# A change to a kernel

A Trainium2 kernel in Tile for eight cores. Each change is traced through the code before it is run; then its result is given, and at the end why.

## The inputs

From the reference program:

~~~python
kernel_name = 'mk_perceiver_d1_seqx_r2_034023'
~~~

The reference program's inputs, by name, type and shape, before any split over the cores:

~~~text
x: bfloat16 [32, 32, 512]
ctx_1024: bfloat16 [32, 257, 512]
L0_xattn_Wq: bfloat16 [512, 512]
L0_xattn_bq: bfloat16 [512]
L0_xattn_Wk: bfloat16 [512, 512]
L0_xattn_bk: bfloat16 [512]
L0_xattn_Wv: bfloat16 [512, 512]
L0_xattn_bv: bfloat16 [512]
L0_xattn_Wo: bfloat16 [512, 512]
L0_xattn_bo: bfloat16 [512]
L0_attn_Wqkv: bfloat16 [512, 512]
L0_attn_temp: bfloat16 [16, 1]
L0_attn_Wout: bfloat16 [512, 512]
L0_attn_bout: bfloat16 [512]
L0_ffn_q_w: bfloat16 [1024, 512]
L0_ffn_k_w: bfloat16 [1024, 512]
L0_ffn_v_w: bfloat16 [64, 512, 128]
L0_ffn_o_w: bfloat16 [64, 128, 512]
L0_ffn_sel_v_w: bfloat16 [64, 512]
L0_ffn_sel_o_w: bfloat16 [64, 512]
L0_ffn_route_scale: bfloat16 [1]
~~~

## The kernel

This version passes the check below.

~~~python
from concourse import mybir
F32 = mybir.dt.float32
BF = mybir.dt.bfloat16
I32 = mybir.dt.int32
ALU = mybir.AluOpType
ACTF = mybir.ActivationFunctionType
AX = mybir.AxisListType
ENG = mybir.EngineType
def input_shard_spec():
    b = ("core_a", "core_b", "hbm")
    return {"x": (b, None, None), "ctx_1024": (b, None, None)}
def kernel(tc, ins, outs):
    nc = tc.nc
    x, ctx = ins["x"], ins["ctx_1024"]
    out = outs[0]
    with (
        tc.sbuf_pool(name="sb", bufs=1) as sb,
        tc.sbuf_pool(name="wk", bufs=1) as wk,
        tc.sbuf_pool(name="w2p", bufs=3) as w2p,
        tc.sbuf_pool(name="big", bufs=24) as big,
        tc.psum_pool(name="pX", bufs=1) as pX,
        tc.psum_pool(name="pY", bufs=1) as pY,
        tc.manual_schedule(engines={ENG.PE, ENG.DVE, ENG.Activation, ENG.Pool, ENG.SP}),
    ):
        x_sb = sb.tile([128, 512], BF, name="x_sb")
        c_sb = sb.tile([128, 512], BF, name="c_sb")
        bq4 = sb.tile([4, 128], BF, name="bq4")
        rows = sb.tile([1, 3, 512], BF, name="rows")
        tr_r = sb.tile([1, 17], BF, name="tr_r")
        def load_c(eng, b):
            eng.dma_start(out=c_sb[32 * b : 32 * b + 32, :], in_=ctx[b, 0:32, :])
        nc.sync.dma_start(out=x_sb[:], in_=x[:, :, :].rearrange("b t d -> (b t) d"))
        load_c(nc.scalar, 1)
        load_c(nc.scalar, 2)
        load_c(nc.gpsimd, 3)
        load_c(nc.sync, 0)
        nc.scalar.dma_start(out=bq4[:], in_=ins["L0_xattn_bq"][:].rearrange("(c p) -> c p", p=128))
        nc.scalar.dma_start(out=rows[:, 0, :], in_=ins["L0_xattn_bv"][:].rearrange("(a o) -> a o", a=1))
        nc.scalar.preload_act_table_set("natural_log_exp_and_others")
        wts = {}
        def load(key, n=4, pc=False):
            ts = []
            for g in range(n // 4):
                t = big.tile([128, 4, 512], BF, name="bigw")
                if pc:
                    nc.sync.dma_start(out=t[:].rearrange("p (a c) o -> p a c o", a=2),
                                      in_=ins[key][:, :].rearrange("(a p c) o -> p a c o", a=2, c=2))
                else:
                    nc.sync.dma_start(out=t[:], in_=ins[key][:, :].rearrange("(c p) o -> p c o", p=128)[:, 4 * g : 4 * g + 4, :])
                ts.append(t)
            wts[key] = ts[0] if n == 4 else ts
        load("L0_xattn_Wk", pc=True)
        load("L0_xattn_Wq", pc=True)
        load("L0_xattn_Wv", pc=True)
        load("L0_attn_Wqkv")
        load("L0_xattn_Wo")
        load("L0_attn_Wout")
        selw = sb.tile([128, 512], BF, name="selw")
        nc.sync.dma_start(out=selw[0:64, :], in_=ins["L0_ffn_sel_v_w"][:, :])
        nc.sync.dma_start(out=selw[64:128, :], in_=ins["L0_ffn_sel_o_w"][:, :])
        load("L0_ffn_q_w", 8)
        load("L0_ffn_k_w", 8)
        vw, ow = ins["L0_ffn_v_w"], ins["L0_ffn_o_w"]
        vts, ots = [], []
        for h in range(16):
            t = big.tile([128, 4, 4, 128], BF, name="bigw")
            nc.sync.dma_start(out=t[:].rearrange("p e (a c) q -> p (e a) (c q)", a=2),
                              in_=vw[4 * h : 4 * h + 4].rearrange("e (a p c) q -> p (e a) (c q)", a=2, c=2))
            vts.append(t)
        for half in range(2):
            for h in range(8):
                t = big.tile([128, 8, 256], BF, name="bigw")
                nc.sync.dma_start(out=t[:], in_=ow[8 * h : 8 * h + 8, :, 256 * half : 256 * half + 256].rearrange("e p d -> p e d"))
                ots.append(t)
        ident = sb.tile([128, 132], BF, name="ident")
        idn = ident[:, 0:128]
        bones = ident[:, 128:132]
        eps = sb.tile([128, 1], F32, name="eps")
        zw = sb.tile([128, 512], BF, name="zw")
        mask = sb.tile([128, 32], BF, name="mask")
        ones_r = sb.tile([1, 128], BF, name="ones_r")
        hsel = sb.tile([128, 4], F32, name="hsel")
        ordi = sb.tile([128, 8], I32, name="ordi")
        nc.vector.memset(zw[:], 0.0)
        nc.vector.memset(idn, 1.0)
        nc.vector.memset(eps[:], 1e-5)
        nc.vector.memset(mask[:], 0.0)
        nc.vector.memset(ones_r[:], 1.0)
        nc.gpsimd.affine_select(out=idn, in_=idn, compare_op=ALU.is_equal, fill=0.0, base=0,
                                pattern=[[-1, 128]], channel_multiplier=1)
        for b in range(4):
            nc.gpsimd.affine_select(out=mask[32 * b : 32 * b + 32, :], in_=mask[32 * b : 32 * b + 32, :],
                                    compare_op=ALU.is_ge, fill=-1e30, base=0, pattern=[[-1, 32]], channel_multiplier=1)
        nc.gpsimd.dma_start(out=rows[:, 1, :], in_=ins["L0_xattn_bo"][:].rearrange("(a o) -> a o", a=1))
        nc.gpsimd.dma_start(out=tr_r[:, 0:16], in_=ins["L0_attn_temp"][:, :].rearrange("h a -> a h"))
        nc.gpsimd.dma_start(out=tr_r[:, 16:17], in_=ins["L0_ffn_route_scale"][:].rearrange("(a o) -> a o", a=1))
        nc.gpsimd.dma_start(out=rows[:, 2, :], in_=ins["L0_attn_bout"][:].rearrange("(a o) -> a o", a=1))
        nc.gpsimd.memset(bones, 0.0)
        nc.gpsimd.memset(hsel[:], 0.0)
        for b in range(4):
            nc.gpsimd.memset(ident[32 * b : 32 * b + 32, 128 + b : 129 + b], 1.0)
            nc.gpsimd.memset(hsel[32 * b : 32 * b + 32, b : b + 1], 1.0)
        for e in range(8):
            nc.gpsimd.memset(ordi[:, e : e + 1], e)
        resA = pX.tile([128, 512], F32, name="resA")
        resB = pY.tile([128, 512], F32, name="resB")
        res = [resA[:, 0:256], resB[:, 0:256]]
        spin_t = [resB]
        def spin(n):
            for _ in range(n):
                nc.tensor.matmul(spin_t[0][:], lhsT=zw[:, 0:128], rhs=zw[:], start=True, stop=True)
        def copy(eng, o, i):
            if eng == "v":
                nc.vector.tensor_copy(o, i)
            else:
                nc.scalar.copy(o, i)
        def mm4(o, ls, rs, start=True, stop=True, skip=False):
            for c in range(4):
                nc.tensor.matmul(o, lhsT=ls(c), rhs=rs(c), start=start and c == 0, stop=stop and c == 3,
                                 skip_group_check=skip)
        def halves(t):
            return [t[:, 0:256], t[:, 256:512]]
        def chunk(t, i):
            return t.rearrange("o (a p c) -> o a c p", a=2, c=2)[:, i // 2, i % 2, :]
        class LN:
            def __init__(self, srcs):
                self.srcs = srcs
                st = wk.tile([128, 2, 6], F32, name="st")
                for a in range(2):
                    nc.vector.bn_stats(out=st[:, a, :], in_=srcs[a])
                self.mv = wk.tile([128, 2], F32, name="mv")
                nc.vector.bn_aggr(out=self.mv[:], in_=st[:])
                self.nm = wk.tile([128, 1], F32, name="nmean")
                nc.vector.tensor_scalar(self.nm[:], self.mv[:, 0:1], -1.0, None, ALU.mult)
                lv = wk.tile([128, 1], F32, name="lv")
                nc.scalar.activation(lv[:], self.mv[:, 1:2], ACTF.Ln, bias=eps[:])
                self.rs = wk.tile([128, 1], F32, name="rstd")
                nc.scalar.activation(self.rs[:], lv[:], ACTF.Exp, scale=-0.5)
                self.h = [wk.tile([128, 256], BF, name=f"ln{a}") for a in range(2)]
            def norm(self):
                nb = wk.tile([128, 1], F32, name="nb")
                nc.scalar.activation(nb[:], self.nm[:], ACTF.Copy, scale=self.rs[:])
                nc.scalar.activation(self.h[1][:], self.srcs[1], ACTF.Identity, scale=self.rs[:], bias=nb[:])
                nc.vector.tensor_scalar(self.h[0][:], self.srcs[0], self.mv[:, 0:1], self.rs[:], ALU.subtract, ALU.mult)
            def to(self, dst, pv4):
                for a in range(2):
                    for c in range(2):
                        nc.tensor.transpose(pv4[:, 2 * a + c, :], self.h[a][:].rearrange("t (p c) -> t c p", c=2)[:, c, :], idn)
                nc.vector.tensor_copy(dst[:], pv4)
        with tc.psum_pool(name="pt", bufs=2) as pt:
            def transposes(dst, srcs, eng):
                p = pt.tile([128, 8, 128], BF, name="tp")
                n = len(srcs)
                for i, s in enumerate(srcs):
                    nc.tensor.transpose(p[:, i, :], s, idn)
                pv = p[:, 0:n, :]
                if len(dst.shape) == 4:
                    pv = pv.rearrange("p (a b) t -> p a b t", a=2)
                copy(eng, dst, pv)
            selT = sb.tile([128, 4, 128], BF, name="selT")
            qkT = [sb.tile([128, 4, 8, 128], BF, name=f"qkT{j}") for j in range(2)]
            wqkvT = sb.tile([128, 4, 512], BF, name="wqkvT")
            woutT = sb.tile([128, 4, 512], BF, name="woutT")
            wq_n, wo_n = wts["L0_attn_Wqkv"], wts["L0_attn_Wout"]
            todo = []
            for c in (0, 2):
                todo.append((wqkvT[:, c : c + 2, :].rearrange("p c (a b) -> p (c a) b", a=4),
                             [chunk(wq_n[:, ob, :], cc) for cc in (c, c + 1) for ob in range(4)]))
            for c in (0, 2):
                todo.append((woutT[:, c : c + 2, :].rearrange("p c (a b) -> p (c a) b", a=4),
                             [wo_n[:, ob, 128 * cc : 128 * cc + 128] for cc in (c, c + 1) for ob in range(4)]))
            todo.append((selT[:], [chunk(selw[:], c) for c in range(4)]))
            for j, key in enumerate(("L0_ffn_q_w", "L0_ffn_k_w")):
                for g in range(2):
                    for c in (0, 2):
                        todo.append((qkT[j][:, c : c + 2, 4 * g : 4 * g + 4, :],
                                     [chunk(wts[key][g][:, i, :], cc) for cc in (c, c + 1) for i in range(4)]))
            def fill(engs):
                for e in engs:
                    transposes(*todo.pop(0), e)
            with tc.psum_pool(name="ps1", bufs=1) as ps1:
                s1 = ps1.tile([128, 4, 512], F32, name="s1")
                Wk, Wv, Wq = (wts["L0_xattn_" + n] for n in ("Wk", "Wv", "Wq"))
                spin(6)
                ln1 = LN(halves(x_sb))
                cT = sb.tile([128, 4, 128], BF, name="cT")
                transposes(cT[:], [chunk(c_sb[:], c) for c in range(4)], "v")
                ln1.norm()
                spin(2)
                def premask(r):
                    nc.tensor.matmul(s1[:, r, 0:128].rearrange("t (c k) -> t c k", c=4), lhsT=idn,
                                     rhs=mask[:].unsqueeze(1).broadcast_to([128, 4, 32]), start=True, stop=True)
                h1T = sb.tile([128, 4, 128], BF, name="h1T")
                kT = sb.tile([128, 4, 128], BF, name="kT")
                for co in range(4):
                    mm4(s1[:, 0, 128 * co : 128 * co + 128], lambda c: Wk[:, c, 128 * co : 128 * co + 128], lambda c: cT[:, c, :])
                nc.scalar.copy(kT[:], s1[:, 0, :])
                ln1.to(h1T, pt.tile([128, 8, 128], BF, name="tp")[:, 0:4, :])
                nc.tensor.matmul(resA[:].rearrange("p (c t) -> p c t", c=4), lhsT=bq4[:],
                                 rhs=ident[0:4, 0:4].unsqueeze(2).broadcast_to([4, 4, 128]), start=True, stop=True)
                premask(1)
                premask(2)
                premask(3)
                spin(1)
                for co in range(4):
                    cs = slice(128 * co, 128 * co + 128)
                    mm4(resA[:, cs], lambda c: Wq[:, c, cs], lambda c: h1T[:, c, :], start=False, skip=True)
                premask(0)
                qT = sb.tile([128, 4, 128], BF, name="qT")
                nc.scalar.copy(qT[:], resA[:])
                spin(1)
                for c in range(4):
                    for b in range(4):
                        for r in range(4):
                            nc.tensor.matmul(s1[32 * b : 32 * b + 32, r, 32 * c : 32 * c + 32],
                                             lhsT=qT[32 * r : 32 * r + 32, c, 32 * b : 32 * b + 32],
                                             rhs=kT[32 * r : 32 * r + 32, c, 32 * b : 32 * b + 32], start=False, stop=True,
                                             tile_position=(32 * r, 32 * b), skip_group_check=True)
                lg = s1[:, :, 0:128].rearrange("t r (c k) -> t r c k", c=4)
                sh = [128, 2, 4, 32]
                mx = wk.tile([128, 4, 4], F32, name="mx")
                df = wk.tile([128, 4, 4, 32], F32, name="df")
                ex = sb.tile([128, 4, 4, 32], BF, name="ex1")
                at = sb.tile([128, 4, 4, 32], BF, name="at1")
                exT = sb.tile([128, 4, 4, 32], BF, name="exT")
                sm = wk.tile([128, 4, 4], F32, name="sm1")
                rc = wk.tile([128, 4, 4], F32, name="rc1")
                S = [slice(0, 2), slice(2, 4)]
                nc.tensor.matmul(resA[:], lhsT=ones_r[:], rhs=rows[:, 0, :], start=True, stop=False)
                mm4(resA[:], lambda c: cT[:, c, :], lambda c: Wv[:, c, :], start=False)
                v_sb = sb.tile([128, 512], BF, name="v_sb")
                for s in S:
                    nc.vector.tensor_reduce(mx[:, s, :], lg[:, s], AX.X, ALU.max)
                for s in S:
                    nc.vector.tensor_tensor(df[:, s], lg[:, s], mx[:, s, :].unsqueeze(3).broadcast_to(sh), ALU.subtract)
                    nc.scalar.activation(ex[:, s], df[:, s], ACTF.Exp, scale=32 ** -0.5)
                nc.scalar.copy(v_sb[:], resA[:])
                fill("a")
                spin(2)
                tbp = pt.tile([128, 8, 128], BF, name="tp")[:].rearrange("p a b -> p (a b)").bitcast(F32)[:, 0:17]
                nc.tensor.matmul(tbp, lhsT=ones_r[:], rhs=tr_r[:], start=True, stop=True)
                trb = sb.tile([128, 17], F32, name="trb")
                nc.scalar.copy(trb[:], tbp)
                hselt = sb.tile([128, 4, 4], F32, name="hselt")
                nc.gpsimd.tensor_tensor(hselt[:], trb[:, 0:16].rearrange("p (c h) -> p c h", c=4),
                                        hsel[:].unsqueeze(1).broadcast_to([128, 4, 4]), ALU.mult)
                for a in range(2):
                    nc.tensor.matmul(res[a], lhsT=ones_r[:], rhs=rows[:, 1, 256 * a : 256 * a + 256], start=True, stop=False)
                    nc.tensor.matmul(res[a], lhsT=idn, rhs=halves(x_sb)[a], start=False, stop=False)
                fill("a")
                def half_sum(s):
                    nc.vector.tensor_reduce(sm[:, s, :], ex[:, s], AX.X, ALU.add)
                    nc.vector.reciprocal(rc[:, s, :], sm[:, s, :])
                def half_norm(s):
                    nc.vector.tensor_tensor(at[:, s], ex[:, s], rc[:, s, :].unsqueeze(3).broadcast_to(sh), ALU.mult)
                def half_tr(s):
                    nc.vector.transpose(exT[:, s].rearrange("p r c q -> p (r c q)"), at[:, s].rearrange("p r c k -> p (r c k)"))
                half_sum(S[0])
                half_norm(S[0])
                half_sum(S[1])
                half_tr(S[0])
                half_norm(S[1])
                half_tr(S[1])
                for r in range(4):
                    for c in range(4):
                        for b in range(4):
                            h = 4 * c + r
                            nc.tensor.matmul(s1[32 * r : 32 * r + 32, b, 128 + 32 * c : 160 + 32 * c],
                                             lhsT=v_sb[32 * b : 32 * b + 32, 32 * h : 32 * h + 32],
                                             rhs=exT[32 * b : 32 * b + 32, r, c, :], start=True, stop=True,
                                             tile_position=(32 * b, 32 * r), skip_group_check=True)
                oT = sb.tile([128, 4, 128], BF, name="oT")
                avv = s1[:, :, 128:256].rearrange("p b (c q) -> p c b q", c=4)
                oTv = oT[:].rearrange("p c (b q) -> p c b q", b=4)
                nc.scalar.copy(oTv[:, :, 2:4], avv[:, :, 2:4])
                nc.vector.tensor_copy(oTv[:, :, 0:2], avv[:, :, 0:2])
                fill("va")
                Wo = wts["L0_xattn_Wo"]
                for a in range(2):
                    mm4(res[a], lambda c: oT[:, c, :], lambda c: Wo[:, c, 256 * a : 256 * a + 256], start=False)
            with tc.psum_pool(name="pm", bufs=3, reuse_waits="tile") as pm, tc.psum_pool(name="ph", bufs=1, reuse_waits="tile") as ph:
                def ph_tile(spinning):
                    t = ph.tile([128, 512], F32, name="hT")
                    spin_t[0] = t
                    return t[:] if spinning else t[:].bitcast(BF)[:, 0:512].rearrange("p (i t) -> p i t", i=4)
                ph_tile(True)
                ln2 = LN(res)
                fill("v")
                spin(2)
                ln2.norm()
                fill("va")
                h2T = sb.tile([128, 4, 128], BF, name="h2T")
                ln2.to(h2T, ph_tile(False))
                ph_tile(True)
                wnat = pm.tile([128, 512], F32, name="mm")
                mm4(wnat[:], lambda c: h2T[:, c, :], lambda c: wqkvT[:, c, :])
                w2n = sb.tile([128, 512], BF, name="w2n")
                nc.scalar.activation(w2n[:], wnat[:], ACTF.Square)
                wp = pm.tile([128, 4, 128], F32, name="mm")
                smp = pm.tile([128, 512], F32, name="mm")
                ssp = smp[:, 0:16]
                for co in range(4):
                    if co == 3:
                        for c in range(4):
                            nc.tensor.matmul(ssp[:, 4 * c : 4 * c + 4], lhsT=w2n[:, 128 * c : 128 * c + 128], rhs=bones, start=True, stop=True)
                    mm4(wp[:, co, :], lambda c: wqkvT[:, c, 128 * co : 128 * co + 128], lambda c: h2T[:, c, :])
                w2T = sb.tile([128, 4, 128], BF, name="w2T")
                nc.scalar.activation(w2T[:], wp[:], ACTF.Square)
                wpc = wk.tile([128, 4, 128], BF, name="wpc")
                nc.scalar.copy(wpc[:], wp[:])
                l2p = smp[:, 16:32]
                ssm = wk.tile([128, 16], F32, name="ssm")
                nc.vector.tensor_scalar(ssm[:], ssp, 1e-24, None, ALU.max)
                rn = wk.tile([128, 16], F32, name="rn")
                nc.vector.reciprocal(rn[:], ssm[:])
                R = wk.tile([128, 16, 4], BF, name="R")
                nc.vector.tensor_tensor(R[:].rearrange("p (c b) h -> p c b h", c=4),
                                        rn[:].rearrange("p (c b) -> p c b", c=4).unsqueeze(3).broadcast_to([128, 4, 4, 4]),
                                        hselt[:].unsqueeze(2).broadcast_to([128, 4, 4, 4]), ALU.mult)
                spin(4)
                for c in range(4):
                    for b in range(4):
                        nc.tensor.matmul(l2p[32 * b : 32 * b + 32, 4 * c : 4 * c + 4], lhsT=w2T[:, c, 32 * b : 32 * b + 32],
                                         rhs=R[:, 4 * c + b, :], start=True, stop=True, skip_group_check=True)
                nm = wk.tile([128, 1], F32, name="nm")
                nc.vector.tensor_reduce(nm[:], l2p, AX.X, ALU.max, negate=True)
                e2 = wk.tile([128, 16], F32, name="e2")
                s2 = wk.tile([128, 1], F32, name="s2")
                nc.scalar.activation(e2[:], l2p, ACTF.Exp, bias=nm[:], accum_out=s2[:])
                e2r = sb.tile([128, 16, 32], BF, name="e2r")
                for g in range(2):
                    gs = slice(8 * g, 8 * g + 8)
                    nc.scalar.activation(e2r[:, gs, :], l2p[:, gs].unsqueeze(2).broadcast_to([128, 8, 32]), ACTF.Exp, bias=nm[:])
                r2 = wk.tile([128, 1], F32, name="r2")
                nc.vector.reciprocal(r2[:], s2[:])
                idr = wk.tile([128, 132], BF, name="idr")
                nc.vector.tensor_scalar(idr[:], ident[:], r2[:], None, ALU.mult)
                Pib = wk.tile([128, 16, 4], BF, name="Pib")
                nc.vector.tensor_tensor(Pib[:], e2[:].unsqueeze(2).broadcast_to([128, 16, 4]),
                                        idr[:, 128:132].unsqueeze(1).broadcast_to([128, 16, 4]), ALU.mult)
                fill("a")
                spin(3)
                pib = pm.tile([128, 4, 128], F32, name="mm")
                sd = smp[:, 64:80]
                dd = smp[:, 80:96]
                for c in range(4):
                    lw = e2r[:, 4 * c : 4 * c + 4, :].rearrange("t h d -> t (h d)")
                    nc.tensor.matmul(sd[:, 4 * c : 4 * c + 4], lhsT=lw, rhs=idr[:, 128:132], start=True, stop=True)
                    nc.tensor.matmul(pib[:, c, :], lhsT=lw, rhs=idr[:, 0:128], start=True, stop=True)
                for c in range(4):
                    for r in range(4):
                        h = 4 * c + r
                        nc.tensor.matmul(dd[32 * r : 32 * r + 32, 4 * c : 4 * c + 4], lhsT=w2n[:, 32 * h : 32 * h + 32],
                                         rhs=Pib[:, h, :], start=True, stop=True, tile_position=(0, 32 * r), skip_group_check=True)
                for a in range(2):
                    nc.tensor.matmul(res[a], lhsT=ones_r[:], rhs=rows[:, 2, 256 * a : 256 * a + 256], start=False, stop=False, skip_group_check=True)
                fill("a")
                spin(4)
                u = wk.tile([128, 4, 128], BF, name="u")
                se = wk.tile([128, 16], F32, name="se")
                den = wk.tile([128, 16], F32, name="den")
                rden = wk.tile([128, 16], F32, name="rden")
                coef = wk.tile([128, 16], F32, name="coef")
                o2T = sb.tile([128, 4, 128], BF, name="o2T")
                def u_half(g):
                    s = slice(2 * g, 2 * g + 2)
                    nc.vector.tensor_tensor(u[:, s, :], pib[:, s, :], wpc[:, s, :], ALU.mult)
                def o2_half(g):
                    nc.vector.tensor_tensor(o2T[:, 2 * g : 2 * g + 2, :].rearrange("p c (b n) -> p (c b) n", b=4),
                                            u[:, 2 * g : 2 * g + 2, :].rearrange("p c (b n) -> p (c b) n", b=4),
                                            coef[:, 8 * g : 8 * g + 8].unsqueeze(2).broadcast_to([128, 8, 32]), ALU.mult)
                nc.vector.tensor_scalar(se[:], sd, 1e-8, None, ALU.add)
                nc.vector.tensor_tensor(den[:], dd, se[:], ALU.add)
                u_half(0)
                nc.vector.reciprocal(rden[:], den[:])
                u_half(1)
                nc.vector.scalar_tensor_tensor(coef[:], se[:], -1.0, rden[:], ALU.mult, ALU.mult)
                o2_half(0)
                o2_half(1)
                for g in range(2):
                    for a in range(2):
                        for c in (2 * g, 2 * g + 1):
                            nc.tensor.matmul(res[a], lhsT=o2T[:, c, :], rhs=woutT[:, c, 256 * a : 256 * a + 256],
                                             start=False, stop=c == 3, skip_group_check=True)
                ln3 = LN(res)
                fill("v")
                spin(2)
                ln3.norm()
                fill("va")
                h3T = sb.tile([128, 4, 128], BF, name="h3T")
                ln3.to(h3T, ph_tile(False))
                zp = pm.tile([128, 16, 8], F32, name="mm")
                mm4(zp[:], lambda c: h3T[:, c, :], lambda c: selT[:, c, :])
                ez = wk.tile([128, 16, 8], F32, name="ez")
                nc.scalar.activation(ez[:], zp[:], ACTF.Exp, scale=-1.0)
                gate = sb.tile([128, 16, 8], F32, name="gate")
                a_ = wk.tile([128, 16, 8], F32, name="ra")
                nc.vector.tensor_scalar(a_[:], ez[:], 2.4e17, 1.0, ALU.min, ALU.add)
                la = wk.tile([128, 16, 8], F32, name="rla")
                nc.scalar.activation(la[:], a_[:], ACTF.Ln)
                sg = wk.tile([128, 16, 8], F32, name="rsg")
                nc.scalar.activation(sg[:], la[:], ACTF.Exp, scale=-1.0)
                def route(j):
                    s = slice(8 * j, 8 * j + 8)
                    sh = [128, 8, 8]
                    def tl(nm, shape=sh, dt=F32):
                        return wk.tile(shape, dt, name=f"{nm}{j}")
                    def bc(t):
                        return t[:].unsqueeze(2).broadcast_to(sh)
                    key = tl("rkey")
                    nc.vector.tensor_scalar(key[:].bitcast(I32), a_[:, s, :].bitcast(I32), -8, None, ALU.bitwise_and)
                    yield
                    nc.vector.tensor_tensor(key[:].bitcast(I32), key[:].bitcast(I32),
                                            ordi[:].unsqueeze(1).broadcast_to(sh), ALU.bitwise_or)
                    yield
                    m1, m2 = tl("rm1", [128, 8]), tl("rm2", [128, 8])
                    f1, f2 = tl("rf1"), tl("rf2")
                    nc.vector.tensor_reduce(m1[:], key[:], AX.X, ALU.min)
                    yield
                    nc.vector.tensor_tensor(f1[:], key[:], bc(m1), ALU.is_equal)
                    yield
                    k2 = tl("rk2")
                    nc.vector.scalar_tensor_tensor(k2[:], f1[:], 1e30, key[:], ALU.mult, ALU.add)
                    yield
                    nc.vector.tensor_reduce(m2[:], k2[:], AX.X, ALU.min)
                    yield
                    nc.vector.tensor_tensor(f2[:], key[:], bc(m2), ALU.is_le)
                    sm_, pm_, q_ = tl("rsm", [128, 8]), tl("rpm", [128, 8]), tl("rq", [128, 8])
                    nc.vector.tensor_tensor(sm_[:], m1[:], m2[:], ALU.add)
                    yield
                    nc.vector.tensor_tensor(pm_[:], m1[:], m2[:], ALU.mult)
                    G = tl("rG")
                    nc.vector.tensor_tensor(G[:], f2[:], sg[:, s, :], ALU.mult)
                    yield
                    nc.vector.scalar_tensor_tensor(sm_[:], pm_[:], 1e-9, sm_[:], ALU.mult, ALU.max)
                    yield
                    nc.vector.reciprocal(q_[:], sm_[:])
                    yield
                    nc.vector.scalar_tensor_tensor(q_[:], q_[:], trb[:, 16:17], pm_[:], ALU.mult, ALU.mult)
                    yield
                    nc.vector.tensor_tensor(gate[:, s, :], G[:], bc(q_), ALU.mult)
                    yield
                for _ in zip(route(0), route(1)):
                    pass
                x2h = sb.tile([128, 256], F32, name="x2h")
                nc.scalar.copy(x2h[:], res[1])
                qkh = [sb.tile([128, 8, 128], BF, name=f"qk{j}") for j in range(2)]
                def proj(j, g):
                    p = pm.tile([128, 4, 128], F32, name="mm")
                    for i in range(4):
                        mm4(p[:, i, :], lambda c: qkT[j][:, c, 4 * g + i, :], lambda c: h3T[:, c, :])
                    copy("a", qkh[j][:, 4 * g : 4 * g + 4, :], p[:])
                for j in range(2):
                    for g in range(2):
                        proj(j, g)
                        fill("a"[: len(todo)])
                assert not todo
        with (
            tc.psum_pool(name="pc", bufs=1, reuse_waits="tile") as pc,
            tc.psum_pool(name="pv", bufs=2, reuse_waits="tile") as pv,
        ):
            vg = sb.tile([128, 8, 128], BF, name="vg")
            nv = [0]
            vb3 = pY.tile([128, 512], F32, name="resB")
            def v_head(h, then=None, mid=None):
                acc = w2p.tile([128, 4, 128], F32, name="vacc")
                for g in range(2):
                    p = vb3 if nv[0] % 3 == 2 else pv.tile([128, 512], F32, name="vps")
                    nv[0] += 1
                    mm4(p[:], lambda c: h3T[:, c, :], lambda c: vts[2 * h + g][:, :, c, :])
                    if g == 0 and then:
                        then()
                    if g == 1 and mid:
                        mid()
                    for i in range(4):
                        e = 4 * g + i
                        gsc = gate[:, h, e : e + 1]
                        src = p[:, 128 * i : 128 * i + 128]
                        slot = (0, 1, 0, 1, 2, 3, 0, 1)[e]
                        dst = acc[:, slot, :]
                        if e in (0, 4, 5):
                            nc.scalar.activation(dst, src, ACTF.Copy, scale=gsc)
                        elif e == 1:
                            nc.vector.tensor_scalar(dst, src, gsc, None, ALU.mult)
                        else:
                            nc.vector.scalar_tensor_tensor(dst, src, gsc, dst, ALU.mult, ALU.add)
                nc.gpsimd.tensor_tensor(acc[:, 0:2, :], acc[:, 0:2, :], acc[:, 2:4, :], ALU.add)
                nc.gpsimd.tensor_tensor(vg[:, h, :], acc[:, 0, :], acc[:, 1, :], ALU.add)
            GA = sb.tile([128, 8, 8, 32], BF, name="GA")
            GT = sb.tile([128, 8, 8, 32], BF, name="GT")
            gobc = sb.tile([128, 8, 8, 4, 32], BF, name="gobc")
            def ga(h):
                nc.vector.tensor_tensor(GA[:, h, :, :], ex3[:, h, :].unsqueeze(1).broadcast_to([128, 8, 32]),
                                        gp[:, h, :].unsqueeze(2).broadcast_to([128, 8, 32]), ALU.mult)
            def gt(g):
                s = slice(2 * g, 2 * g + 2)
                nc.vector.transpose(GT[:, s].rearrange("p h e k -> p (h e k)"), GA[:, s].rearrange("p h e k -> p (h e k)"))
            def ctx_pair(g, engs):
                ps = [pc.tile([128, 2, 256], F32, name=f"cx{b}") for b in range(4)]
                for i in range(2):
                    h = 2 * g + i
                    for b in range(4):
                        nc.tensor.matmul(ps[b][:, i, :], lhsT=vg[32 * b : 32 * b + 32, h, :],
                                         rhs=GT[32 * b : 32 * b + 32, h].rearrange("p e q -> p (e q)"),
                                         start=True, stop=True, tile_position=(32 * b, 0), skip_group_check=True)
                for b in range(4):
                    copy(engs[b], gobc[:, 2 * g : 2 * g + 2, :, b, :].rearrange("p h e q -> p (h e) q"),
                         ps[b][:].rearrange("p h (e q) -> p (h e) q", e=8))
            lg3 = pc.tile([128, 2, 256], F32, name="cx0")[:, 0, :].rearrange("t (h k) -> t h k", h=8)
            def logits3():
                for h in range(8):
                    for b in range(4):
                        nc.tensor.matmul(lg3[32 * b : 32 * b + 32, h, :], lhsT=qkh[0][:, h, 32 * b : 32 * b + 32],
                                         rhs=qkh[1][:, h, 32 * b : 32 * b + 32], start=True, stop=True, skip_group_check=True)
            ex3 = wk.tile([128, 8, 32], BF, name="ex3")
            def softmax3():
                mx3 = wk.tile([128, 8], F32, name="mx3")
                nc.vector.tensor_reduce(mx3[:], lg3, AX.X, ALU.max)
                df3 = wk.tile([128, 8, 32], F32, name="df3")
                nc.vector.tensor_tensor(df3[:], lg3, mx3[:].unsqueeze(2).broadcast_to([128, 8, 32]), ALU.subtract)
                nc.scalar.activation(ex3[:], df3[:], ACTF.Exp, scale=128 ** -0.5)
            v_head(0, logits3, softmax3)
            v_head(1)
            sm3 = wk.tile([128, 8], F32, name="sm3")
            nc.vector.tensor_reduce(sm3[:], ex3[:], AX.X, ALU.add)
            rc3 = wk.tile([128, 8], F32, name="rc3")
            nc.vector.reciprocal(rc3[:], sm3[:])
            gp = wk.tile([128, 8, 8], BF, name="gp")
            nc.vector.tensor_tensor(gp[:], gate[:, 8:16, :], rc3[:].unsqueeze(2).broadcast_to([128, 8, 8]), ALU.mult)
            v_head(2)
            ga(0)
            ga(1)
            v_head(3)
            gt(0)
            v_head(4)
            ctx_pair(0, "avaa")
            ga(2)
            ga(3)
            v_head(5)
            gt(1)
            v_head(6)
            ctx_pair(1, "avaa")
            ga(4)
            ga(5)
            v_head(7)
            gt(2)
            ga(6)
            ga(7)
            gt(3)
            cuts = [(0, 256), (256, 512)]
            every = [sb.tile([128, 8, b - a], BF, name=f"every{a}") for a, b in cuts]
            mine = [sb.tile([128, b - a], BF, name=f"mine{a}") for a, b in cuts]
            accs = [res[0], vb3[:, 0:256]]
            def o_head(j, h):
                a, b = cuts[j]
                for e in range(8):
                    nc.tensor.matmul(accs[j], lhsT=gobc[:, h, e].rearrange("p b q -> p (b q)"), rhs=ots[8 * j + h][:, e, :],
                                     start=j > 0 and h == 0 and e == 0, stop=h == 7 and e == 7, skip_group_check=True)
            def publish(j):
                a, b = cuts[j]
                if j == 0:
                    nc.vector.tensor_copy(mine[j][:], accs[j])
                else:
                    nc.vector.tensor_tensor(mine[j][:], accs[j], x2h[:], ALU.add)
                with tc.collective(replica_groups=[list(range(8))], shared_outs=[every[j][:]], sems=1) as cc:
                    (recv,) = cc.sems
                    inc = cc.remote_dma_broadcast_einops(every[j][:], mine[j][:], remote_sem=recv, repeat="R p f -> S p R f")
                    cc.wait_inc(recv, inc, acquire=[every[j][:]])
                nc.sync.dma_start(out=out[:, :, a:b].rearrange("(r b) t d -> (b t) r d", r=8), in_=every[j][:])
            o_head(0, 0)
            o_head(0, 1)
            ctx_pair(2, "avaa")
            o_head(0, 2)
            o_head(0, 3)
            ctx_pair(3, "avav")
            for h in range(4, 8):
                o_head(0, h)
            publish(0)
            for h in range(8):
                o_head(1, h)
            publish(1)
~~~

## The check

Each version is built for the chip and then run in the instruction-level simulator with its race detector on. The run must end, and the outputs must be finite and agree with the reference within bounds. A version can fail by a data race, a semaphore race, a deadlock, NaN or inf, wrong values, a read of memory that it has not written, or a refusal by the build. The simulator fills memory that was never written with NaN and refuses most reads of bytes that still belong to an earlier tile. Tile gives a tile its slot at its first write; tiles of one tag take their slots in the order in which the code first writes them, while other ready work may be reordered; a deadlock over slots is found when the kernel is built. The race detector takes semaphore waits and drains, with what follows from them, as order. Queue order serves between TensorE's matmuls and transposes, except in the row-tile case below; on another engine it does not order a compute instruction's write after an earlier compute instruction's read, whatever the distance. It also counts as data races, when nothing orders them, two engines on one PSUM bank and 32-partition quadrant, reads included; two matmuls from different row tiles of one tiling mode into one bank and quadrant; and two Pool instructions in which different Q7 cores both read or both write the same 16 partitions, the cores being counted from each operand's start partition. A wait on an engine's compute instruction covers its earlier compute instructions. Most reads of SBUF or PSUM bytes last written under another tensor's name are refused, padding included.

## Change 1, to the kernel above

~~~diff
--- before.py
+++ after.py
@@ -27,13 +27,9 @@
         bq4 = sb.tile([4, 128], BF, name="bq4")
         rows = sb.tile([1, 3, 512], BF, name="rows")
         tr_r = sb.tile([1, 17], BF, name="tr_r")
-        def load_c(eng, b):
+        nc.sync.dma_start(out=x_sb[:], in_=x[:, :, :].rearrange("b t d -> (b t) d"))
+        for b, eng in enumerate((nc.scalar, nc.scalar, nc.gpsimd, nc.gpsimd)):
             eng.dma_start(out=c_sb[32 * b : 32 * b + 32, :], in_=ctx[b, 0:32, :])
-        nc.sync.dma_start(out=x_sb[:], in_=x[:, :, :].rearrange("b t d -> (b t) d"))
-        load_c(nc.scalar, 1)
-        load_c(nc.scalar, 2)
-        load_c(nc.gpsimd, 3)
-        load_c(nc.sync, 0)
         nc.scalar.dma_start(out=bq4[:], in_=ins["L0_xattn_bq"][:].rearrange("(c p) -> c p", p=128))
         nc.scalar.dma_start(out=rows[:, 0, :], in_=ins["L0_xattn_bv"][:].rearrange("(a o) -> a o", a=1))
         nc.scalar.preload_act_table_set("natural_log_exp_and_others")
@@ -75,6 +71,8 @@
         ident = sb.tile([128, 132], BF, name="ident")
         idn = ident[:, 0:128]
         bones = ident[:, 128:132]
+        ones32 = sb.tile([128, 32], BF, name="ones32")
+        nc.gpsimd.memset(ones32[:], 1.0)
         eps = sb.tile([128, 1], F32, name="eps")
         zw = sb.tile([128, 512], BF, name="zw")
         mask = sb.tile([128, 32], BF, name="mask")
@@ -179,29 +177,27 @@
                 for e in engs:
                     transposes(*todo.pop(0), e)
             with tc.psum_pool(name="ps1", bufs=1) as ps1:
-                s1 = ps1.tile([128, 4, 512], F32, name="s1")
+                s1 = [ps1.tile([128, 2, 512], F32, name=f"s1{i}") for i in range(2)]
                 Wk, Wv, Wq = (wts["L0_xattn_" + n] for n in ("Wk", "Wv", "Wq"))
                 spin(6)
                 ln1 = LN(halves(x_sb))
                 cT = sb.tile([128, 4, 128], BF, name="cT")
                 transposes(cT[:], [chunk(c_sb[:], c) for c in range(4)], "v")
                 ln1.norm()
-                spin(2)
                 def premask(r):
-                    nc.tensor.matmul(s1[:, r, 0:128].rearrange("t (c k) -> t c k", c=4), lhsT=idn,
+                    nc.tensor.matmul(s1[r // 2][:, r % 2, 0:128].rearrange("t (c k) -> t c k", c=4), lhsT=idn,
                                      rhs=mask[:].unsqueeze(1).broadcast_to([128, 4, 32]), start=True, stop=True)
+                for r in (1, 2, 3):
+                    premask(r)
+                spin(1)
                 h1T = sb.tile([128, 4, 128], BF, name="h1T")
                 kT = sb.tile([128, 4, 128], BF, name="kT")
                 for co in range(4):
-                    mm4(s1[:, 0, 128 * co : 128 * co + 128], lambda c: Wk[:, c, 128 * co : 128 * co + 128], lambda c: cT[:, c, :])
-                nc.scalar.copy(kT[:], s1[:, 0, :])
+                    mm4(s1[0][:, 0, 128 * co : 128 * co + 128], lambda c: Wk[:, c, 128 * co : 128 * co + 128], lambda c: cT[:, c, :])
+                nc.scalar.copy(kT[:], s1[0][:, 0, :])
                 ln1.to(h1T, pt.tile([128, 8, 128], BF, name="tp")[:, 0:4, :])
                 nc.tensor.matmul(resA[:].rearrange("p (c t) -> p c t", c=4), lhsT=bq4[:],
                                  rhs=ident[0:4, 0:4].unsqueeze(2).broadcast_to([4, 4, 128]), start=True, stop=True)
-                premask(1)
-                premask(2)
-                premask(3)
-                spin(1)
                 for co in range(4):
                     cs = slice(128 * co, 128 * co + 128)
                     mm4(resA[:, cs], lambda c: Wq[:, c, cs], lambda c: h1T[:, c, :], start=False, skip=True)
@@ -209,14 +205,15 @@
                 qT = sb.tile([128, 4, 128], BF, name="qT")
                 nc.scalar.copy(qT[:], resA[:])
                 spin(1)
-                for c in range(4):
-                    for b in range(4):
-                        for r in range(4):
-                            nc.tensor.matmul(s1[32 * b : 32 * b + 32, r, 32 * c : 32 * c + 32],
-                                             lhsT=qT[32 * r : 32 * r + 32, c, 32 * b : 32 * b + 32],
-                                             rhs=kT[32 * r : 32 * r + 32, c, 32 * b : 32 * b + 32], start=False, stop=True,
-                                             tile_position=(32 * r, 32 * b), skip_group_check=True)
-                lg = s1[:, :, 0:128].rearrange("t r (c k) -> t r c k", c=4)
+                for g in range(2):
+                    for c in range(4):
+                        for b in range(4):
+                            for r in (2 * g, 2 * g + 1):
+                                nc.tensor.matmul(s1[g][32 * b : 32 * b + 32, r % 2, 32 * c : 32 * c + 32],
+                                                 lhsT=qT[32 * r : 32 * r + 32, c, 32 * b : 32 * b + 32],
+                                                 rhs=kT[32 * r : 32 * r + 32, c, 32 * b : 32 * b + 32], start=False, stop=True,
+                                                 tile_position=(32 * r, 32 * b), skip_group_check=True)
+                lg = [t[:, :, 0:128].rearrange("t r (c k) -> t r c k", c=4) for t in s1]
                 sh = [128, 2, 4, 32]
                 mx = wk.tile([128, 4, 4], F32, name="mx")
                 df = wk.tile([128, 4, 4, 32], F32, name="df")
@@ -230,9 +227,9 @@
                 mm4(resA[:], lambda c: cT[:, c, :], lambda c: Wv[:, c, :], start=False)
                 v_sb = sb.tile([128, 512], BF, name="v_sb")
                 for s in S:
-                    nc.vector.tensor_reduce(mx[:, s, :], lg[:, s], AX.X, ALU.max)
+                    nc.vector.tensor_reduce(mx[:, s, :], lg[s.start // 2], AX.X, ALU.max)
                 for s in S:
-                    nc.vector.tensor_tensor(df[:, s], lg[:, s], mx[:, s, :].unsqueeze(3).broadcast_to(sh), ALU.subtract)
+                    nc.vector.tensor_tensor(df[:, s], lg[s.start // 2], mx[:, s, :].unsqueeze(3).broadcast_to(sh), ALU.subtract)
                     nc.scalar.activation(ex[:, s], df[:, s], ACTF.Exp, scale=32 ** -0.5)
                 nc.scalar.copy(v_sb[:], resA[:])
                 fill("a")
@@ -265,16 +262,15 @@
                     for c in range(4):
                         for b in range(4):
                             h = 4 * c + r
-                            nc.tensor.matmul(s1[32 * r : 32 * r + 32, b, 128 + 32 * c : 160 + 32 * c],
+                            nc.tensor.matmul(s1[b // 2][32 * r : 32 * r + 32, b % 2, 128 + 32 * c : 160 + 32 * c],
                                              lhsT=v_sb[32 * b : 32 * b + 32, 32 * h : 32 * h + 32],
                                              rhs=exT[32 * b : 32 * b + 32, r, c, :], start=True, stop=True,
                                              tile_position=(32 * b, 32 * r), skip_group_check=True)
                 oT = sb.tile([128, 4, 128], BF, name="oT")
-                avv = s1[:, :, 128:256].rearrange("p b (c q) -> p c b q", c=4)
                 oTv = oT[:].rearrange("p c (b q) -> p c b q", b=4)
-                nc.scalar.copy(oTv[:, :, 2:4], avv[:, :, 2:4])
-                nc.vector.tensor_copy(oTv[:, :, 0:2], avv[:, :, 0:2])
-                fill("va")
+                for i, eng in enumerate("va"):
+                    copy(eng, oTv[:, :, 2 * i : 2 * i + 2], s1[i][:, :, 128:256].rearrange("p b (c q) -> p c b q", c=4))
+                fill("v")
                 Wo = wts["L0_xattn_Wo"]
                 for a in range(2):
                     mm4(res[a], lambda c: oT[:, c, :], lambda c: Wo[:, c, 256 * a : 256 * a + 256], start=False)
@@ -284,9 +280,9 @@
                     spin_t[0] = t
                     return t[:] if spinning else t[:].bitcast(BF)[:, 0:512].rearrange("p (i t) -> p i t", i=4)
                 ph_tile(True)
+                fill("a")
                 ln2 = LN(res)
                 fill("v")
-                spin(2)
                 ln2.norm()
                 fill("va")
                 h2T = sb.tile([128, 4, 128], BF, name="h2T")
@@ -300,14 +296,13 @@
                 smp = pm.tile([128, 512], F32, name="mm")
                 ssp = smp[:, 0:16]
                 for co in range(4):
-                    if co == 3:
-                        for c in range(4):
-                            nc.tensor.matmul(ssp[:, 4 * c : 4 * c + 4], lhsT=w2n[:, 128 * c : 128 * c + 128], rhs=bones, start=True, stop=True)
                     mm4(wp[:, co, :], lambda c: wqkvT[:, c, 128 * co : 128 * co + 128], lambda c: h2T[:, c, :])
                 w2T = sb.tile([128, 4, 128], BF, name="w2T")
                 nc.scalar.activation(w2T[:], wp[:], ACTF.Square)
                 wpc = wk.tile([128, 4, 128], BF, name="wpc")
                 nc.scalar.copy(wpc[:], wp[:])
+                for c in range(4):
+                    nc.tensor.matmul(ssp[:, 4 * c : 4 * c + 4], lhsT=w2n[:, 128 * c : 128 * c + 128], rhs=bones, start=True, stop=True)
                 l2p = smp[:, 16:32]
                 ssm = wk.tile([128, 16], F32, name="ssm")
                 nc.vector.tensor_scalar(ssm[:], ssp, 1e-24, None, ALU.max)
@@ -317,7 +312,7 @@
                 nc.vector.tensor_tensor(R[:].rearrange("p (c b) h -> p c b h", c=4),
                                         rn[:].rearrange("p (c b) -> p c b", c=4).unsqueeze(3).broadcast_to([128, 4, 4, 4]),
                                         hselt[:].unsqueeze(2).broadcast_to([128, 4, 4, 4]), ALU.mult)
-                spin(4)
+                spin(3)
                 for c in range(4):
                     for b in range(4):
                         nc.tensor.matmul(l2p[32 * b : 32 * b + 32, 4 * c : 4 * c + 4], lhsT=w2T[:, c, 32 * b : 32 * b + 32],
@@ -333,50 +328,48 @@
                     nc.scalar.activation(e2r[:, gs, :], l2p[:, gs].unsqueeze(2).broadcast_to([128, 8, 32]), ACTF.Exp, bias=nm[:])
                 r2 = wk.tile([128, 1], F32, name="r2")
                 nc.vector.reciprocal(r2[:], s2[:])
-                idr = wk.tile([128, 132], BF, name="idr")
-                nc.vector.tensor_scalar(idr[:], ident[:], r2[:], None, ALU.mult)
+                br = wk.tile([128, 4], BF, name="br")
+                nc.vector.tensor_scalar(br[:], bones, r2[:], None, ALU.mult)
                 Pib = wk.tile([128, 16, 4], BF, name="Pib")
                 nc.vector.tensor_tensor(Pib[:], e2[:].unsqueeze(2).broadcast_to([128, 16, 4]),
-                                        idr[:, 128:132].unsqueeze(1).broadcast_to([128, 16, 4]), ALU.mult)
-                fill("a")
-                spin(3)
-                pib = pm.tile([128, 4, 128], F32, name="mm")
+                                        br[:].unsqueeze(1).broadcast_to([128, 16, 4]), ALU.mult)
+                idr = wk.tile([128, 128], BF, name="idr")
+                nc.vector.tensor_scalar(idr[:], idn, r2[:], None, ALU.mult)
                 sd = smp[:, 64:80]
                 dd = smp[:, 80:96]
+                for dst, w in ((sd, None), (dd, w2n)):
+                    for c in range(4):
+                        for r in range(4):
+                            h = 4 * c + r
+                            nc.tensor.matmul(dst[32 * r : 32 * r + 32, 4 * c : 4 * c + 4],
+                                             lhsT=w[:, 32 * h : 32 * h + 32] if w else ones32[:], rhs=Pib[:, h, :],
+                                             start=True, stop=True, tile_position=(0, 32 * r), skip_group_check=True)
+                pib = pm.tile([128, 4, 128], F32, name="mm")
                 for c in range(4):
-                    lw = e2r[:, 4 * c : 4 * c + 4, :].rearrange("t h d -> t (h d)")
-                    nc.tensor.matmul(sd[:, 4 * c : 4 * c + 4], lhsT=lw, rhs=idr[:, 128:132], start=True, stop=True)
-                    nc.tensor.matmul(pib[:, c, :], lhsT=lw, rhs=idr[:, 0:128], start=True, stop=True)
-                for c in range(4):
-                    for r in range(4):
-                        h = 4 * c + r
-                        nc.tensor.matmul(dd[32 * r : 32 * r + 32, 4 * c : 4 * c + 4], lhsT=w2n[:, 32 * h : 32 * h + 32],
-                                         rhs=Pib[:, h, :], start=True, stop=True, tile_position=(0, 32 * r), skip_group_check=True)
+                    nc.tensor.matmul(pib[:, c, :], lhsT=e2r[:, 4 * c : 4 * c + 4, :].rearrange("t h d -> t (h d)"), rhs=idr[:],
+                                     start=True, stop=True)
                 for a in range(2):
                     nc.tensor.matmul(res[a], lhsT=ones_r[:], rhs=rows[:, 2, 256 * a : 256 * a + 256], start=False, stop=False, skip_group_check=True)
-                fill("a")
-                spin(4)
-                u = wk.tile([128, 4, 128], BF, name="u")
+                fill("aa")
+                spin(1)
                 se = wk.tile([128, 16], F32, name="se")
                 den = wk.tile([128, 16], F32, name="den")
                 rden = wk.tile([128, 16], F32, name="rden")
                 coef = wk.tile([128, 16], F32, name="coef")
                 o2T = sb.tile([128, 4, 128], BF, name="o2T")
-                def u_half(g):
-                    s = slice(2 * g, 2 * g + 2)
-                    nc.vector.tensor_tensor(u[:, s, :], pib[:, s, :], wpc[:, s, :], ALU.mult)
-                def o2_half(g):
-                    nc.vector.tensor_tensor(o2T[:, 2 * g : 2 * g + 2, :].rearrange("p c (b n) -> p (c b) n", b=4),
-                                            u[:, 2 * g : 2 * g + 2, :].rearrange("p c (b n) -> p (c b) n", b=4),
-                                            coef[:, 8 * g : 8 * g + 8].unsqueeze(2).broadcast_to([128, 8, 32]), ALU.mult)
+                wc = wk.tile([128, 4, 128], F32, name="wc")
                 nc.vector.tensor_scalar(se[:], sd, 1e-8, None, ALU.add)
                 nc.vector.tensor_tensor(den[:], dd, se[:], ALU.add)
-                u_half(0)
                 nc.vector.reciprocal(rden[:], den[:])
-                u_half(1)
                 nc.vector.scalar_tensor_tensor(coef[:], se[:], -1.0, rden[:], ALU.mult, ALU.mult)
-                o2_half(0)
-                o2_half(1)
+                for g in range(2):
+                    s = slice(2 * g, 2 * g + 2)
+                    nc.vector.tensor_tensor(wc[:, s, :].rearrange("p c (b n) -> p (c b) n", b=4),
+                                            wpc[:, s, :].rearrange("p c (b n) -> p (c b) n", b=4),
+                                            coef[:, 8 * g : 8 * g + 8].unsqueeze(2).broadcast_to([128, 8, 32]), ALU.mult)
+                for g in range(2):
+                    s = slice(2 * g, 2 * g + 2)
+                    nc.vector.tensor_tensor(o2T[:, s, :], pib[:, s, :], wc[:, s, :], ALU.mult)
                 for g in range(2):
                     for a in range(2):
                         for c in (2 * g, 2 * g + 1):
@@ -384,7 +377,7 @@
                                              start=False, stop=c == 3, skip_group_check=True)
                 ln3 = LN(res)
                 fill("v")
-                spin(2)
+                spin(1)
                 ln3.norm()
                 fill("va")
                 h3T = sb.tile([128, 4, 128], BF, name="h3T")
~~~

### Trace

1. The diff, in order:
   - `load_c` goes. The four `c_sb` blocks load by scalar (b=0,1) and gpsimd (b=2,3).
   - New SBUF tile `ones32` [128,32] BF, memset on Pool.
   - `s1` [128,4,512] becomes two tiles [128,2,512], tags `s10` and `s11`. `spin(2)` is dropped and `premask(1..3)` moves above the K projection.
   - The logits loop is grouped by g, and `lg` becomes a list.
   - The max/subtract reads, the AV outputs and the `oT` copies are re-indexed. One fill "a" moves below `ph_tile(True)`, and a `spin(2)` after `ln2` goes.
   - The `ssp` matmuls move after `wp` and its copies. `spin(4)` becomes `spin(3)`.
   - `idr` [128,132] splits into `br` [128,4] and `idr` [128,128]. `sd` is now made from `ones32` and `Pib`, and `pib` is written after `sd`/`dd`.
   - `u` is replaced by `wc` F32, the fills become "aa", and the spins shrink.

2. Context loads: `enumerate((nc.scalar, nc.scalar, nc.gpsimd, nc.gpsimd))` gives b=0,1,2,3, so rows 0:32, 32:64, 64:96 and 96:128 are all written. Neither source nor dtype changes, and SP is no longer needed. The name `b` now lives at kernel level, but every later use rebinds it. Closed.

3. `ones32`: the Pool memset covers partitions 0..127 from start 0. Its Pool neighbours are the DMA starts before it and `affine_select` on `idn` (start 0, the same core-to-partition mapping) after it. No other Pool instruction touches its bytes. Its only readers are the `sd` matmuls, a cross-engine dependency that gets a semaphore. It is written before the first read.

4. PSUM space: pX 1 bank, pY 1, pt 2 (each [128,8,128] BF is 2 KiB), and ps1 2+2 = 4. The total is 8 of 8, as the old 4-bank `s1` gave.

5. Do the early premasks lose their bits? `premask(1)` writes `s1[0][:,1,0:128]`, and 2 and 3 write `s1[1]` banks 0 and 1. The K projection then starts groups in `s1[0][:,0,...]`. The Trainium skill's PSUM page says a first matmul clears only the 2 KiB bank that holds its output. Bank 1 of `s1[0]` is therefore untouched. `premask(0)` still comes after `nc.scalar.copy(kT[:], s1[0][:, 0, :])`, so it replaces K after the read and sets columns 0:128. The logits with `start=False` add to the mask in all four banks.

6. Logits by hand: g=0, c=0, b=0 issues r=0 to `s1[0]` bank 0 and r=1 to bank 1. A middle trip g=1, c=0, b=2 issues r=2 and r=3 to `s1[1]` banks 0 and 1, partitions 64:96. The last, g=1, c=3, b=3, r=3, writes columns 96:128 of `s1[1]` bank 1. Row tile r always owns global bank r, so no two row tiles share one. DVE may now read `lg[0]` while PE writes g=1, but those banks differ.

7. Softmax reads: `s.start // 2` is 0 then 1. `lg[i]` is [128,2,4,32], equal to `sh`, and the reduce gives [128,2,4] into `mx[:, s, :]`. Shapes agree.

8. AV: output `s1[b // 2][32r.., b % 2, 128+32c..]` with row tile b, so row tile b owns global bank b, the same row tile that wrote that bank's logits. Could it clear something still read? The `lg` reads precede `at`/`exT`, and no accumulation remains open. Copies: i=0 on DVE takes b=0,1 from `s1[0]`, and i=1 on ACT takes b=2,3 from `s1[1]`. Views are [128,4,2,32] on both sides, and the two engines read different banks.

9. Fill count: `todo` holds 2+2+1+8 = 13. New use: a, a, v (3), a (4), v (5), va (7), aa (9), v (10), va (12), then the last one inside the proj loop (13). `wqkvT` is done at 2, `woutT` at 4 and `selT` at 5, each before its reader. The thirteenth is `qkT[1]` g=1 c=2, filled after `proj(0,0)` and read in `proj(1,1)`. `assert not todo` holds.

10. First `ph_tile(True)`: with `spin(2)` removed, is that tile ever touched? The fills use `pt`, and no spin stands before `ph_tile(False)`. So it is never written or read. A slot is taken at first write, so this tile takes none, and the next `hT` tile takes the only slot for the `ln2` transposes. No reader meets unwritten bytes. The later `ph_tile(True)` is written by `spin(3)`. A builder complaint about an untouched tile is not shown by the printed lines.

11. pm slots: `wnat`, `wp`, `smp` are first written in that order. `pib` takes `wnat`'s slot, freed by the `w2n` Square. `zp` takes `wp`'s, freed by `w2T` and `wpc`. Program order agrees, so there is no slot cycle.

12. `sd` in the `smp` bank: the old matmul needed `e2r`, so ACT's reads of `l2p` were over. The new one needs only `Pib`, which needs `e2` and `s2`. Can PE write columns 64:80 while ACT still reads `l2p` for `e2r`? By data flow alone, yes: same bank, all quadrants, a collision. However, both go through one tile `smp`, and Tile's dependency tracking serializes any same-bank pair of two engines within a tensor. PE waits for the two `e2r` activations. DVE's `nm` read is earlier still.

13. `sd` values: old column 4c+b, partition 32r+d, summed e2·r2 over tokens of batch b for head 4c+r. New: `ones32` transposed times `Pib[:, h, :]` sums e2·br over tokens for h=4c+r, to rows 32r..32r+31. These are equal up to bf16 rounding. Last trip c=3, r=3: h=15, columns 12:16, rows 96:128. Tile position (0,32r) fits K=128, M=32, and row tile 0 is common to all. `if w` uses a tile object's truth; an ordinary object is true, so `dd` keeps `w2n`.

14. `br` reads `bones`, written on Pool, with an F32 pointer scalar. `idr` [128,128] feeds `pib` with N=128. `wc` = `wpc`·`coef` on [128,8,32], where coef index 4c+b matches (c b). `o2T` = `pib`·`wc` has one PSUM input and an SBUF output. The product is the old one regrouped, with an F32 intermediate.

15. `ssp` after `wp`: four starts into `smp` columns 0:16, all non-accumulating, then read by `ssm`. This is only an order change; `w2n` was written earlier.

16. Weighing: no certain fault appears. The riskiest new access is the `sd` write beside ACT's `l2p` reads in `smp`, closed by bank-level serialization within one tile. The untouched `hT` tile and `if w` remain small builder risks. The forecast is a pass.

Verdict before the run: it passes the check (chance of passing: 83 in 100).

### Result

The version passed the check.

## Why change 1 passed

A near version read memory that it had not written, or went out of bounds:

~~~text
concourse.bass_interp.WorkerFailure: Worker process crashed during simulation: 1 (exit code 1), 2 (exit code 1), 3 (exit code 1), 4 (exit code 1), 5 (exit code 1), 6 (exit code 1), 7 (exit code 1), 8 (exit code 1)
Worker 1 raised ValueError: c_sb_115: access pattern [[16384, 4], [1, 16384]] at element offset 0, with 2-byte elements, spans bytes [0, 32768) of each partition, counted from the tensor's first byte there, but the tensor's bytes there are [0, 1024). On trn2 a run past the end does not wrap into the next partition: it lands on whatever is allocated after the tensor in the same one. Keep the access inside the tensor, or allocate one tensor that covers the whole range
[cut]
~~~

From that version to this one:

~~~diff
--- before.py
+++ after.py
@@ -29,5 +29,6 @@
         tr_r = sb.tile([1, 17], BF, name="tr_r")
         nc.sync.dma_start(out=x_sb[:], in_=x[:, :, :].rearrange("b t d -> (b t) d"))
-        nc.scalar.dma_start(out=c_sb[:].rearrange("(b t) d -> b t d", b=4), in_=ctx[:, 0:32, :])
+        for b, eng in enumerate((nc.scalar, nc.scalar, nc.gpsimd, nc.gpsimd)):
+            eng.dma_start(out=c_sb[32 * b : 32 * b + 32, :], in_=ctx[b, 0:32, :])
         nc.scalar.dma_start(out=bq4[:], in_=ins["L0_xattn_bq"][:].rearrange("(c p) -> c p", p=128))
         nc.scalar.dma_start(out=rows[:, 0, :], in_=ins["L0_xattn_bv"][:].rearrange("(a o) -> a o", a=1))
~~~

The easiest place to break is the context load. `c_sb` is [128, 512] BF, so each partition holds 1024 bytes. The near version loaded it in one DMA through `c_sb[:].rearrange("(b t) d -> b t d", b=4)`. Its message prints the pattern [[16384, 4], [1, 16384]]. Dim 0 steps 32 rows of 512 elements, and the other dims merge into a run of 16384 elements, 32768 bytes, in a tensor with 1024 there.

The Trainium skill's SBUF page takes an operand's partitions from dim 0 alone. Its DMA page says a later dim that steps whole partitions is applied inside the partition's row, in unrelated bytes. The message states the same for a run past the end.

This version writes `eng.dma_start(out=c_sb[32 * b : 32 * b + 32, :], in_=ctx[b, 0:32, :])` for b = 0 to 3. Dim 0 steps one row over 32 partitions, each row is 512 elements, and the blocks 0:32, 32:64, 64:96 and 96:128 fill all 128. Batches are blocked by separate DMAs.

The other exposed place, `sd` written while ACT may still read `l2p` in the same bank, is held by both being slices of `smp`, within which Tile serializes two engines on a bank. No chip run is shown.

The trace in hindsight. The forecast was right. Step 2 decided the context load: it counts the four row blocks and finds all 128 written, though it does not name the rule that partitions come from dim 0 alone. Step 12 covered the main ordering risk, but one remark in it is false. The old `sd` matmuls for c = 0 and 1 read only `e2r[:, 0:8, :]`, so by data flow ACT's second `e2r` activation could still be reading `l2p`; the same-bank order within `smp` covered the old code too, and the step's conclusion stands. Recounted: PSUM in the first phase is 1 + 1 + 2 + 4 = 8 banks, and the fills are 13 against 2 + 2 + 1 + 8 = 13 entries. Two doubts rested on a guess about the builder: the untouched first `ph_tile(True)` tile in step 10, and the truth value in `if w` in step 13. The pass settles both for this build and simulator.

To carry over. When a DMA into an SBUF tile is split or merged by batch, check that the partitions of the SBUF side come from dim 0 alone, and that later dims stay within one partition's bytes.
